# A change to a kernel

A Trainium2 kernel in raw Bass. Each change is traced through the code before it is run; then its result is given, and at the end why.

## The inputs

The reference program's inputs, by name, type and shape:

~~~text
L0_attn_x: float32 [32, 256, 128]
L0_attn_w_qkv: float32 [384, 128]
L0_attn_b_qkv: float32 [384]
L0_attn_w1_write: float32 [64, 128]
L0_attn_w2_write: float32 [64, 128]
L0_attn_w1_read: float32 [64, 128]
L0_attn_w2_read: float32 [64, 128]
L0_attn_w_out: float32 [128, 128]
L0_attn_b_out: float32 [128]
L0_attn_decay_logits: float32 [16]
L0_attn_bias_scale: float32 [16]
L0_ffn_Wg: float32 [128, 8]
L0_ffn_W1: float32 [8, 128, 256]
L0_ffn_W2: float32 [8, 128, 256]
L0_ffn_W3: float32 [8, 256, 128]
L0_c: float32 [32, 128]
L0_wmod: float32 [128, 768]
~~~

## The kernel

This version passes the check below. Parts that the changes do not touch are left out, as marked.

~~~python
import concourse.bass as bass
from concourse import mybir
from contextlib import ExitStack
fp32 = mybir.dt.float32
f32r = mybir.dt.float32r
bf16 = mybir.dt.bfloat16
i32 = mybir.dt.int32
u32 = mybir.dt.uint32
ALU = mybir.AluOpType
ACT = mybir.ActivationFunctionType
AX = mybir.AxisListType
P = 128
NB, T, D = 32, 256, 128
H, DH, PD = 16, 8, 4
NT = T // P
E, HF = 8, 256
NS, NM, NR = 6, 14, 6
# ... lines 18 to 26 left out
RAW0 = NS * NM
TOP = NS * NV
SCALE = float(DH) ** -0.5
# ... lines 30 to 33 left out
        self.sem, self.per = sem, per
def wait(eng, signal, batch, k=None):
# ... lines 36 to 52 left out
GROUPS = [(0, 2), (2, 10), (10, 26), (26, NB)]
# ... lines 54 to 58 left out
def live(batch):
    return not isinstance(batch, int) or 0 <= batch < NB
# ... lines 61 to 70 left out
def iterations(engine, body):
    for b in range(-4, NB + 4):
# ... lines 73 to 75 left out
def build(nc, x, w_qkv, b_qkv, w1_write, w2_write, w1_read, w2_read, w_out, b_out,
          decay_logits, bias_scale, Wg, W1, W2, W3, c, wmod, out):
    with ExitStack() as whole:
        def sb(stack, name, shape, dt=fp32):
            return stack.enter_context(nc.sbuf_tensor(name, shape, dt))
        held = []
        def sem(name):
            held.append(nc.alloc_semaphore(name=name))
            return held[-1]
# ... lines 85 to 92 left out
        x_all = sb(whole, "x_all", [P, NB * NT * D])
# ... lines 94 to 101 left out
        w_lo = sb(whole, "w_lo", [P, E, 2 * HF], f32r)
        w3 = sb(whole, "w3", [P, E, 2, D])
        expert_i = sb(whole, "expert_i", [1, TILES + RING], i32)
        row_i = sb(whole, "row_i", [1, TILES], i32)
        xg = nc.dram_tensor("xg", (XROWS, ROW), fp32).ap()
        yab = nc.dram_tensor("yab", (YROWS, D), fp32).ap()
        kq_rows = [nc.dram_tensor(f"kq_rows{n}", (2, TOP, H, T), bf16).ap() for n in range(2)]
        mod_rows = nc.dram_tensor("mod_rows", (NB, D), fp32).ap()
        mod = sb(whole, "mod", [P, 6, NB])
        ident = sb(whole, "ident", [P, P])
        mod_stored, zeros_stored, w_loaded = sem("mod_stored"), sem("zeros_stored"), sem("w_loaded")
# ... lines 113 to 116 left out
        bias_kq = a("bias_kq", [P, 2])
        gate_bias = a("gate_bias", [P, NB])
# ... lines 119 to 121 left out
        decay = a("decay", [P, H, P])
        line_decay = a("line_decay", [6 * H, 2, P])
# ... lines 124 to 127 left out
        ids = a("ids", [P, NB, NT, 2], i32)
        modr = a("modr", [NB, D])
# ... lines 130 to 140 left out
def setup(nc, stack, sem, sb, v):
    x, mod, ident = v["x"], v["mod"], v["ident"]
    w_proj, decay = v["w_proj"], v["decay"]
    with stack:
# ... lines 145 to 148 left out
        c_raw = s("c_raw", [NB, D])
        wmod_sb = s("wmod_sb", [P, 6 * D])
        bout = s("bout", [P, 1]); bias_qkv = s("bias_qkv", [P, 3 * D]); bias_v = s("bias_v", [P, 1]); bias_out = s("bias_out", [P, 1])
        bscale = s("bscale", [P, H]); zero_rows = s("zero_rows", [P, P], bf16)
        bias_turned = s("bias_turned", [P, 2, D]); log_rep = s("log_rep", [P, 6, H])
        logit = s("logit", [P, H])
        az = s("az", [P, H]); ez = s("ez", [P, H]); lz = s("lz", [P, H]); lam = s("lam", [P, H]); lam2 = s("lam2", [P, H])
        silu_c = s("silu_c", [P, NB])
        dist_i = s("dist_i", [P, P], i32); dist = s("dist", [P, P])
        steps_i = s("steps_i", [P, 2, P], i32); line_log = s("line_log", [6 * H, 1])
        e_i = s("e_i", [P, E], i32); eb_i = s("eb_i", [P, E], i32); ec_i = s("ec_i", [P, E], i32); no_i = s("no_i", [1, TILES], i32)
        tri0 = s("tri0", [P, P]); tri1 = s("tri1", [P, P])
        mask0 = s("mask0", [P, P]); mask1 = s("mask1", [P, P])
        ga_abs = s("ga_abs", [P, 2, NB]); ga_sign = s("ga_sign", [P, 2, NB]); ga_two = s("ga_two", [P, 2, NB])
        tA = stack.enter_context(nc.psum_tensor("tA", [P, 512], fp32))
        tB = stack.enter_context(nc.psum_tensor("tB", [P, 512], fp32))
        tC = stack.enter_context(nc.psum_tensor("tC", [P, 512], fp32))
        tD = stack.enter_context(nc.psum_tensor("tD", [P, 512], fp32))
        ld_w, ld_c, ld_v, ld_x, ld_d = (sem(n) for n in ("ld_w", "ld_c", "ld_v", "ld_x", "ld_d"))
# ... lines 168 to 174 stand in the diff
            @block.sync
            def _(sp):
                sp.dma_start(wq_raw[:], v["w_qkv"].rearrange("(m p) d -> p m d", p=P)).then_inc(ld_w, 16)
                for n, w in enumerate(("w1_write", "w1_read", "w2_write", "w2_read")):
                    sp.dma_start(wl_raw[:, n, :], v[w]).then_inc(ld_w, 16)
                sp.dma_start(wo_raw[:], v["w_out"]).then_inc(ld_w, 16)
# ... lines 181 to 190 stand in the diff
                n = [0]
                def step(ins):
                    ins.then_inc(pool_step, 1)
                    n[0] += 1
                    pool.wait_ge(pool_step, n[0])
                step(nc.gpsimd.memset(ident[:], 0.0))
                nc.gpsimd.affine_select(out=ident[:], in_=ident[:], compare_op=ALU.not_equal, fill=1.0, base=0,
                                        pattern=[[-1, P]], channel_multiplier=1).then_inc(ident_ok, 1)
                step(nc.gpsimd.iota(dist_i[:], pattern=[[1, P]], base=0, channel_multiplier=-1))
                nc.gpsimd.tensor_scalar(dist[:], dist_i[:], 0.0, None, ALU.max)
                step(nc.gpsimd.iota(steps_i[:, 0, :], pattern=[[-1, P]], base=P, channel_multiplier=0))
                step(nc.gpsimd.iota(steps_i[:, 1, :], pattern=[[1, P]], base=0, channel_multiplier=0))
                nc.gpsimd.tensor_copy(v["line_decay"][:], steps_i[0:6 * H]).then_inc(cols_ok, 1)
                step(nc.gpsimd.iota(e_i[:], pattern=[[1, E]], base=0, channel_multiplier=0))
# ... lines 205 to 208 left out
                nc.gpsimd.iota(v["ids"][:], pattern=[[NT, NB], [1, NT], [NB * T, 2]], base=0, channel_multiplier=NB * NT)
                nc.gpsimd.iota(eb_i[:], pattern=[[CAP, E]], base=0, channel_multiplier=0)
                nc.gpsimd.iota(no_i[:], pattern=[[1, TILES]], base=0, channel_multiplier=0)
                nc.gpsimd.memset(tri0[:], 1.0)
                step(nc.gpsimd.iota(ec_i[:], pattern=[[CAP, E]], base=0, channel_multiplier=1))
# ... lines 214 to 216 left out
                step(nc.gpsimd.affine_select(out=tri1[:], in_=tri0[:], compare_op=ALU.is_gt, fill=0.0, base=0,
                                             pattern=[[1, P]], channel_multiplier=-1))
                nc.gpsimd.tensor_copy(v["trib"][:], tri1[:])
                step(nc.gpsimd.memset(v["pads"][:], 0.0))
                step(nc.gpsimd.iota(v["pads"][:, :, D:D + 1].bitcast(i32), pattern=[[P, 16], [0, 1]], base=2 * NB * T,
                                    channel_multiplier=1))
                step(nc.gpsimd.memset(mask0[:], 0.0))
                step(nc.gpsimd.affine_select(out=mask1[:], in_=mask0[:], compare_op=ALU.is_ge, fill=MASK, base=0,
                                             pattern=[[-1, P]], channel_multiplier=1))
# ... lines 226 to 247 stand in the diff
                pe.wait_ge(ld_c, 16 * 2)
                nc.tensor.transpose(tC[:, 256:256 + NB], c_raw[:], ident[0:NB, 0:NB]).then_inc(cT_ok, 1)
                pe.wait_ge(ld_w, 16 * 6)
                for m in range(3):
                    nc.tensor.transpose(tA[:, m * P:(m + 1) * P], wq_raw[:, m, :], ident[:])
                nc.tensor.transpose(tA[:, 3 * P:4 * P], wo_raw[:], ident[:])
# ... lines 254 to 274 stand in the diff
                act.dma_start(wmod_sb[:], v["wmod"]).then_inc(ld_c, 16)
                act.dma_start(logit[:], v["decay_logits"].rearrange("(a n) -> a n", a=1).broadcast_to([P, H])).then_inc(ld_d, 16)
                act.dma_start(bscale[:], v["bias_scale"].rearrange("(a n) -> a n", a=1).broadcast_to([P, H])).then_inc(ld_v, 16)
                act.dma_start(bias_qkv[:], v["b_qkv"].rearrange("(a n) -> a n", a=1).broadcast_to([P, 3 * D])).then_inc(ld_v, 16)
                act.dma_start(bout[:], v["b_out"].rearrange("(p a) -> p a", a=1)).then_inc(ld_v, 16)
                act.dma_start(v["wg_sb"][:], v["Wg"]).then_inc(ld_v, 16)
                act.wait_ge(cT_ok, 1)
                nc.scalar.activation(silu_c[:], tC[:, 256:256 + NB], ACT.Silu).then_inc(silu_ok, 1)
                act.wait_ge(az_ok, 1)
# ... lines 284 to 298 stand in the diff
                def step(ins):
                    ins.then_inc(dve_step, 1)
                    n[0] += 1
                    dve.wait_ge(dve_step, n[0])
                for par in range(2):
                    nc.vector.memset(v["QF"][par].rearrange("p h t -> p (h t)").bitcast(u32), 0)
                dve.wait_ge(ld_d, 16)
                step(nc.vector.tensor_scalar(lam2[:], logit[:], -1.0, None, ALU.mult))
# ... lines 307 to 309 left out
                by_dim = lambda t: t.rearrange("p (h d) -> p d h", d=DH)
                nc.vector.tensor_copy(w_proj[:, 0:P].rearrange("p (d h) -> p d h", d=DH), by_dim(tA[:, P:2 * P]))
                nc.vector.tensor_scalar(w_proj[:, P:2 * P].rearrange("p (d h) -> p d h", d=DH), by_dim(tA[:, 0:P]), SCALE, None, ALU.mult)
                nc.vector.tensor_copy(w_proj[:, 2 * P:3 * P], tA[:, 2 * P:3 * P])
                nc.vector.tensor_copy(v["w_outT"][:], tA[:, 3 * P:4 * P])
                for n4 in range(4):
                    nc.vector.tensor_copy(w_proj[:, 384 + 64 * n4:448 + 64 * n4].rearrange("p (i h) -> p i h", i=PD),
                                          tB[:, 64 * n4:64 * n4 + 64].rearrange("p (h i) -> p i h", i=PD))
                dve.wait_ge(ld_v, 64)
                nc.vector.memset(v["line_scale"][:, 0:NT, :], 1.0)
                nc.vector.tensor_copy(v["line_scale"][:, NT:2 * NT, :], bscale[:].unsqueeze(1).broadcast_to([P, NT, H]))
                dve.wait_ge(ln_ok, 1)
                step(nc.vector.scalar_tensor_tensor(out=lam[:], in0=lam2[:], scalar=0.0, in1=lz[:], op0=ALU.max, op1=ALU.add))
                step(nc.vector.tensor_scalar(ez[:], lam[:], -1.0, None, ALU.mult))
# ... lines 324 to 340 stand in the diff
                    nc.vector.tensor_scalar(mod[:, m, :], mod[:, m, :], 1.0, None, ALU.add)
                gates = mod[:, 2:6:3, :]
                nc.vector.tensor_scalar(ga_sign[:], gates, 0.0, 2.0, ALU.is_ge, ALU.mult)
                step(nc.vector.tensor_scalar(ga_two[:], gates, -1.0, None, ALU.mult))
                step(nc.vector.tensor_tensor(ga_abs[:], ga_two[:], gates, ALU.max))
# ... lines 346 to 351 stand in the diff
    x_all, mod, ident = v["x_all"], v["mod"], v["ident"]
    run, onesb, trib, xg, kq_rows = v["run"], v["onesb"], v["trib"], v["xg"], v["kq_rows"]
    w_proj, w_outT, bias_kq, decay = v["w_proj"], v["w_outT"], v["bias_kq"], v["decay"]
    causal, identb = v["causal"], v["identb"]
    KT2 = 2 * NT
    with stack.enter_context(ExitStack()):
        a = lambda name, shape, dt=fp32: sb(stack, name, shape, dt)
# ... lines 359 to 362 left out
        line_part = a("line_part", [6 * H, 3, 3 * T], bf16)
# ... lines 364 to 376 left out
        st1 = a("st1", [P, 2, NT, 6]); mv1 = a("mv1", [P, NB, NT, 2])
        nm1, nb1, ve1, rs1 = (a(n, [P, NB, NT]) for n in ("nm1", "nb1", "ve1", "rs1"))
# ... lines 379 to 411 left out
        is_past = by_tile(decay)
# ... lines 413 to 415 left out
        w_hi, w_lo, expert_i, row_i, pads = v["w_hi"], v["w_lo"], v["expert_i"], v["row_i"], v["pads"]
# ... lines 417 to 427 left out
        line_decayed, line_high, line_rested, line_mid, line_low = (
            signal(n) for n in ("line_decayed", "line_high", "line_rested", "line_mid", "line_low"))
# ... lines 430 to 432 left out
        peak_step, peaked = signal("peak_step", 4), signal("peaked", 2)
        peak_split = signal("peak_split", 4)
        peak_loaded = [signal(f"peak_loaded{n}", 16) for n in range(2)]
        inc_ready, weighed = signal("inc_ready", 8), signal("weighed", 8)
        sc_ready, added, exped, pv_ready = (signal(n, 8) for n in ("sc_ready", "added", "exped", "pv_ready"))
        head_out = signal("head_out", 2)
        recip = signal("recip", 2)
# ... lines 440 to 445 stand in the diff
            sem(n) for n in ("counted", "table_step", "pads_known", "padded", "w_high"))
        flat = cross[:].rearrange("p k x -> p (k x)")
        triple = 3 * H
        cross_first = flat[:, 0:16 * triple].rearrange("p (k x) -> p k x", k=2)[:, :, 0:6 * triple] \
            .rearrange("p k (t x) -> p k t x", t=NT)[:, :, :, 0:triple].rearrange("p k t (r h) -> p k t r h", h=H)
        cross_last = flat[:, triple:13 * triple].rearrange("p (k x) -> p k x", k=2) \
# ... lines 452 to 462 left out
        with nc.Block() as block:
            @block.sync
            def _(sp):
                def hold(signal, batch, k=None):
                    wait(sp, signal, batch, k)
                    settle(sp, sp_settled)
                def slots(par, kq, rows):
                    if rows == "raw":
                        return kq_rows[par][kq, RAW0:TOP].rearrange("(s r) h t -> (r h) s t", s=NS)
                    main = kq_rows[par][kq, 0:RAW0].rearrange("(s r) h t -> r h s t", s=NS)
                    main = main[0:DH] if rows == "dims" else main[DH:NM]
                    return main.rearrange("r h s t -> (r h) s t")
                def spread(dst, parts, kq, done):
                    for s0, count, part in COMP_K if kq == 0 else COMP_Q:
                        src = parts[:, part:part + 1].broadcast_to([parts.shape[0], count, parts.shape[2]]) if kq == 0 else parts[:, 0:count]
                        sp.dma_start(dst[:, s0:s0 + count], src).then_inc(done, 16)
                def store_dims(jb, par):
                    hold(dim_low, jb)
                    for kq in range(2):
                        spread(slots(par, kq, "dims"), dim_part[:, :, kq], kq, dims_stored.sem)
                def store_lines(jb, par):
                    hold(line_low, jb)
                    for kq in range(2):
                        half = slice(kq * P, kq * P + P)
                        spread(slots(par, kq, "raw"), line_part[:, :, kq * T:(kq + 1) * T], kq, lines_stored.sem)
                        spread(slots(par, kq, "decayed")[:, :, half], line_part[:, :, 2 * T + kq * P:2 * T + (kq + 1) * P], kq, lines_stored.sem)
                def load_rows(jb, par, half):
# ... lines 490 to 494 left out
                    for quarter in (2 * half, 2 * half + 1):
                        heads = slice(4 * quarter, 4 * quarter + 4)
                        done = rows_loaded[quarter].sem
                        sp.dma_start(KT[par][0:TOP, heads, :], kq_rows[par][0, :, heads, :]).then_inc(done, 16)
                        sp.dma_start(QF[par][0:RAW0, heads, :], kq_rows[par][1, 0:RAW0, heads, :]).then_inc(done, 16)
                        sp.dma_start(QI[par][RAW0:TOP, heads, :], kq_rows[par][1, RAW0:TOP, heads, :]).then_inc(done, 16)
                def load_peaks(jb, par, half):
                    hold(used[f"max{half}"], jb)
                    sp.dma_start(QF[par][TOP:TOP + 3, 8 * half:8 * half + 8, :], peakT[half][:]).then_inc(peak_loaded[half].sem, 16)
                def body(b, par):
                    if live(b):
                        load_peaks(b, par, 1)
                    if live(b + 1):
                        load_rows(b + 1, 1 - par, 1)
                    if live(b + 2):
                        store_lines(b + 2, par)
                    if live(b + 1):
                        load_peaks(b + 1, 1 - par, 0)
                    if live(b + 2):
# ... lines 514 to 519 stand in the diff
                iterations(sp, body)
                sp.dma_start(xg[E * CAP:XROWS, :].rearrange("(n p) d -> p n d", p=P), pads[:, 8:16, :]).then_inc(padded, 16)
                sp.wait_ge(pads_known, 1)
                pad(sp, mybir.EngineType.SP, range(0, 4))
                sp.wait_ge(padded, 16 * (E + 1))
            @block.tensor
            def _(pe):
# ... lines 527 to 535 left out
                def scores(b, par, p):
# ... lines 537 to 539 left out
                    for n in range(2):
# ... lines 541 to 543 left out
                        last = nc.tensor.matmul(diagonal(sc, n), causal[:], identb[:].unsqueeze(1).broadcast_to([P, 2, P]),
                                                start=False, stop=True)
                    last.then_inc(sc_ready.sem, 1)
                def prescores(b, par, p):
# ... lines 548 to 550 left out
                    for n in range(2):
# ... lines 552 to 554 left out
                        last = nc.tensor.matmul(diagonal(pre, n), identb[:], causal[:].unsqueeze(1).broadcast_to([P, 2, P]),
# ... lines 556 to 571 left out
                def job(n, b, par):
# ... lines 573 to 579 left out
                    if name == "norm":
                        wait(pe, normed, jb)
                        for t in range(NT):
                            last = nc.tensor.transpose(B[:, t * P:(t + 1) * P], xhat[:, t, :], ident[:])
                    elif name == "kq":
# ... lines 585 to 596 left out
                    elif name == "lineT":
                        wait(pe, line_turn, jb)
                        for k in range(KT2):
                            last = nc.tensor.transpose(B[0:6 * H, k * P:(k + 1) * P], line_tok[:, k].rearrange("p c h -> p (c h)"),
                                                       ident[:])
# ... lines 602 to 612 left out
                    elif name[:-1] == "head":
                        wait(pe, head_out, jb, int(name[-1]) + 1)
                        for t in range(NT):
                            for quad in range(2):
                                last = nc.tensor.transpose(B[:, (2 * t + quad) * P:(2 * t + quad + 1) * P],
                                                           headT[:, quad * T + t * P:quad * T + (t + 1) * P], ident[:])
                    elif name == "attnT":
                        wait(pe, used["head1"], jb)
                        for t in range(NT):
                            last = nc.tensor.transpose(B[:, t * P:(t + 1) * P], attn[:, t, :], ident[:])
# ... lines 623 to 625 left out
                    elif name == "res":
                        wait(pe, used["out"], jb)
                        settle(pe, pe_settled)
                        for t in range(NT):
                            blk = slice(t * P, (t + 1) * P)
                            nc.tensor.matmul(B[:, blk], ident[:], x_all[:, span(jb * T + t * P, P)], start=True, stop=False)
                            last = nc.tensor.matmul(B[:, blk], yT[:, blk], ident[:], start=False, stop=True)
                    elif name == "norm2":
                        wait(pe, normed2, jb)
                        for t in range(NT):
                            last = nc.tensor.transpose(B[:, t * P:(t + 1) * P], xhat2[:, t, :], ident[:])
                    elif name == "back":
                        wait(pe, used["norm2"], jb)
                        for t in range(NT):
                            last = nc.tensor.transpose(B[:, t * P:(t + 1) * P], h2T[:, t * P:(t + 1) * P], ident[:])
                    elif name == "rank":
# ... lines 642 to 646 left out
                        nc.tensor.matmul(B[:, 0:NT * E].rearrange("p (t e) -> p t e", t=NT), ident[:],
                                         v["ebase"][:].unsqueeze(1).broadcast_to([P, NT, E]), start=False, stop=False)
                        last = nc.tensor.matmul(B[:, 0:NT * E].rearrange("p (t e) -> p t e", t=NT), onesb[:],
                                                run[:].unsqueeze(1).broadcast_to([P, NT, E]), start=False, stop=True)
# ... lines 651 to 678 left out
                def jobs(b, par, p, place):
                    for n, (slot, where, _, _, _) in enumerate(JOBS):
# ... lines 681 to 684 left out
                wait(pe, run_added, NB - 1)
                wait(pe, maxed, NB - 1)
                nc.tensor.matmul(pre[:, 0, 0:E], onesb[:], run[:], start=True, stop=True).then_inc(counted, 1)
            @block.vector
            def _(dve):
                def body(b, par):
                    for p in range(8):
                        if p == 0 and live(b) and not live(b - 1):
                            weigh(b, 0)
                        if live(b):
# ... lines 695 to 697 left out
                            nc.vector.tensor_tensor(diag, diag, tt[p % 2][:], ALU.add).then_inc(added.sem, 1)
# ... lines 699 to 716 left out
                        if b == NB + 1:
                            weights_rest(p)
                def weights_rest(e):
                    dve.wait_ge(w_high, e + 1)
                    nc.vector.tensor_tensor(w_lo[:, e, :], w_lo[:, e, :].bitcast(fp32), w_hi[:, e, :].bitcast(fp32), ALU.subtract)
                def bank_copies(b, p):
                    if p == 3 and live(b - 3):
                        jb = b - 3
                        wait(dve, ready["rank"], jb)
                        wait(dve, slots_ready, jb - 1)
                        B = bank[BANK["rank"]]
                        nc.vector.tensor_tensor(
# ... lines 729 to 734 stand in the diff
                        tt[p % 2][:], inc[:], decay[:, 2 * p:2 * p + 2, :].unsqueeze(2).broadcast_to([P, 2, NT, P]),
                        ALU.mult).then_inc(weighed.sem, 1)
                def first_stats(batches):
                    for jb in batches:
                        wait(dve, var, jb - 2)
                        for t in range(NT):
# ... lines 741 to 746 left out
                def extras(b, par, p):
                    if p == 0 and live(b - 3):
                        jb = b - 3
                        wait(dve, route_step, jb, 2)
                        nc.vector.tensor_tensor(
                            hot[:], v["iota8"][:].unsqueeze(1).unsqueeze(1).broadcast_to([P, NT, 2, E]),
                            topi[:, :, 0:2].unsqueeze(3).broadcast_to([P, NT, 2, E]), ALU.is_equal)\
# ... lines 754 to 772 left out
                    if p == 4 and live(b + 3):
# ... lines 774 to 779 left out
                        nc.vector.tensor_scalar(norm_half[:], norm_sq[:], 1e-24, -0.5, ALU.max, ALU.mult).then_inc(clamped.sem, 1)
                    if p == 3 and live(b - 3):
# ... lines 782 to 788 left out
                        nc.vector.tensor_scalar(eg1[:], egap[:], 1.0, None, ALU.add).then_inc(route_step.sem, 1)
# ... lines 790 to 792 left out
                        for t in range(NT):
                            last = nc.vector.tensor_scalar(mine[:, t, 1, D + 1:D + 2], egap[:, t:t + 1], mine[:, t, 0, D + 1:D + 2], None, ALU.mult)
# ... lines 795 to 822 left out
                def heads_norm(jb, half):
# ... lines 824 to 826 left out
                    nc.vector.reciprocal(rden[:], B[:, :, :, DH]).then_inc(recip.sem, 1)
# ... lines 828 to 830 left out
                    nc.vector.tensor_tensor(
                        attn[:, :, 64 * half:64 * half + 64].rearrange("p t (q d) -> p t q d", d=DH), B[:, :, :, 0:DH],
                        rden[:].unsqueeze(3).broadcast_to([P, NT, 8, DH]), ALU.mult).then_inc(used[f"head{half}"].sem, 1)
# ... lines 834 to 839 left out
                def step(ins):
                    ins.then_inc(table_step, 1)
                    n[0] += 1
                    dve.wait_ge(table_step, n[0])
# ... lines 844 to 846 left out
                step(nc.vector.memset(expert_i[:], 0))
                dve.wait_ge(counted, 1)
                nc.vector.tensor_tensor(pad_at[:], pre[:, 0, 0:E], v["ecol"][:], ALU.add).then_inc(pads_known, 1)
                step(nc.vector.tensor_scalar(count_i[:], pre[0:1, 0, 0:E], float(P - 1), None, ALU.add))
                step(nc.vector.tensor_scalar(tiles_i[:], count_i[:], 7, None, ALU.logical_shift_right))
# ... lines 852 to 867 left out
            def _(act):
                def evacuate(name, jb, par):
# ... lines 870 to 872 left out
                    if name == "norm":
                        wait(act, ready["v"], jb - 2)
                        nc.scalar.activation(hT[par][:, 1:T + 1], B[:, 0:T], ACT.Identity, bias=mod[:, 0, one(jb)],
                                             scale=mod[:, 1, one(jb)]).then_inc(done, 1)
# ... lines 877 to 882 left out
                    elif name == "lineT":
                        wait(act, line_low, jb - 1)
                        nc.scalar.activation(line_val[:, 0:2 * T], B[0:6 * H, :], ACT.Copy).then_inc(done, 1)
                    elif name == "lines":
                        wait(act, outered, jb - 1)
                        nc.scalar.activation(lines[:], B[:, :].rearrange("p (t s i) -> p s t i", t=NT, s=4), ACT.Copy).then_inc(done, 1)
                    elif name == "v":
                        wait(act, pv_ready, jb - 2)
                        nc.scalar.activation(VP[par][:, :, :, 0:DH], B[:, 0:T].rearrange("p (t h d) -> p t h d", t=NT, d=DH),
                                             ACT.Copy).then_inc(done, 1)
                    elif name[:-1] == "max":
                        half = int(name[-1])
                        wait(act, peak_loaded[half], jb - 1)
                        nc.scalar.activation(peakT[half][:], B[0:24, 0:T], ACT.Copy, scale=-1.0).then_inc(done, 1)
                    elif name == "res":
                        nc.scalar.activation(x_all[:, span(jb * T, T)], B[:, 0:T], ACT.Copy).then_inc(done, 1)
                    elif name == "attnT":
                        nc.scalar.activation(attnT[:], B[:, 0:T], ACT.Copy).then_inc(done, 1)
                    elif name == "out":
                        wait(act, ready["res"], jb - 1)
                        nc.scalar.activation(yT[:], B[:, 0:T], ACT.Identity, bias=v["gate_bias"][:, one(jb)],
                                             scale=mod[:, 2, one(jb)]).then_inc(done, 1)
                    elif name == "norm2":
                        wait(act, ready["back"], jb - 1)
                        nc.scalar.activation(h2T[:], B[:, 0:T], ACT.Identity, bias=mod[:, 3, one(jb)],
                                             scale=mod[:, 4, one(jb)]).then_inc(done, 1)
                    elif name == "back":
                        wait(act, scattered, jb - 2)
                        nc.scalar.activation(stage[par][:, :, :, 0:D], B[:, 0:T].rearrange("p (t d) -> p t d", t=NT).unsqueeze(2)
                                             .broadcast_to([P, NT, 2, D]), ACT.Copy).then_inc(done, 1)
# ... lines 913 to 917 left out
                def exponentials(b, p):
                    wait(act, added, b, p + 1)
                    wait(act, pv_ready, b, p - 3)
                    nc.scalar.activation(PT[p % 4][:], sc[:, :, 0:3 * P], ACT.Exp).then_inc(exped.sem, 1)
                def heads_out(jb, half):
                    wait(act, pv_ready, jb, 4 * half + 4)
                    wait(act, ready[f"head{1 - half}"], jb if half else jb - 1)
                    nc.scalar.activation(headT[:], pv[:, :, :].rearrange("p q t -> p (q t)"),
                                         ACT.Copy).then_inc(head_out.sem, 1)
                def body(b, par):
                    for p in range(8):
# ... lines 929 to 942 left out
                        if p == 0 and live(b + 2):
                            wait(act, line_decayed, b + 2)
                            wait(act, lines_stored, b + 1)
                            nc.scalar.activation(line_part[:, 0, :], line_val[:], ACT.Copy).then_inc(line_high.sem, 1)
                        if p == 2 and live(b + 2):
                            wait(act, line_rested, b + 2)
                            nc.scalar.activation(line_part[:, 1, :], line_rest[:], ACT.Copy).then_inc(line_mid.sem, 1)
# ... lines 950 to 952 left out
                        if p == 2 and live(b - 3):
                            wait(act, route_step, b - 3, 1)
                            wait(act, probs, b - 4)
                            for t in range(NT):
                                last = nc.scalar.activation(egap[:, t:t + 1], top[:, t, 0:1], ACT.Exp, bias=top[:, t, 1:2], scale=-1.0)
                            last.then_inc(gap_exp.sem, 1)
                        if p == 3 and live(b + 3):
                            wait(act, used["kq"], b + 3)
                            wait(act, dims_stored, b + 2)
                            nc.scalar.activation(dim_part[:, 0], dim_val[:], ACT.Copy).then_inc(dim_high.sem, 1)
                        if p == 4 and live(b - 2):
                            evacuate("norm2", b - 2, par)
                        if p == 5 and live(b + 3):
                            wait(act, clamped, b + 3)
                            nc.scalar.activation(norm_ln[:], norm_half[:], ACT.Ln, scale=-2.0).then_inc(logged.sem, 1)
                            wait(act, logged, b + 3)
                            wait(act, newton_step, b + 2)
                            nc.scalar.activation(root[:], norm_ln[:], ACT.Exp, scale=-0.5).then_inc(rooted.sem, 1)
                            wait(act, rooted, b + 3)
                            nc.scalar.activation(newton[0][:], root[:], ACT.Square).then_inc(root_squared.sem, 1)
                        if p == 7 and live(b + 3):
                            wait(act, dim_rested, b + 3)
                            nc.scalar.activation(dim_part[:, 1], dim_rest[:], ACT.Copy).then_inc(dim_mid.sem, 1)
                        if p == 7 and live(b + 4):
                            group = [n for n, (lo, hi) in enumerate(GROUPS) if lo <= b + 4 < hi][0]
                            wait(act, shift, group)
                            normalise(b + 4, rs1[:, b + 4], nb1[:, b + 4], xhat, ready["norm"], normed)
                        if b == NB:
                            weights_first(p)
                def weights_first(e):
                    if e == 0:
                        act.wait_ge(v["w_loaded"], 16 * 3)
                        wait(act, sc_ready, NB - 1)
                        wait(act, pre_ready, NB - 1)
                    nc.scalar.activation(w_hi[:, e, :], w_lo[:, e, :].bitcast(fp32), ACT.Copy).then_inc(w_high, 1)
                def normalise(jb, rs, nb, xhat, read, done):
                    wait(act, read, jb - 1)
                    settle(act, act_settled)
                    for t in range(NT):
                        last = nc.scalar.activation(xhat[:, t, :], x_all[:, span(jb * T + t * D, D)], ACT.Identity,
                                                    bias=nb[:, t:t + 1], scale=rs[:, t:t + 1])
# ... lines 994 to 1000 left out
            def _(pool):
                def body(b, par):
                    for p in range(8):
# ... lines 1004 to 1027 left out
                        if p == 5 and live(b + 3):
                            line_values(b + 3)
                            wait(pool, dim_high, b + 3)
                            nc.gpsimd.tensor_tensor(dim_rest[:], dim_val[:], dim_part[:, 0], ALU.subtract).then_inc(dim_rested.sem, 1)
                        if p == 6 and live(b - 3):
                            scatter(b - 3, 1 - par, 2)
                        if p == 7 and live(b - 3):
# ... lines 1035 to 1040 stand in the diff
                            wait(pool, dim_mid, b + 3)
                            nc.gpsimd.tensor_tensor(dim_part[:, 2], dim_rest[:], dim_part[:, 1], ALU.subtract).then_inc(dim_low.sem, 1)
                def first_inverse(group):
                    lo, hi = GROUPS[group]
                    wait(pool, var, hi - 1)
                    nc.gpsimd.tensor_scalar(ve1[:, lo:hi], mv1[:, lo:hi, :, 1], EPS, None, ALU.add).then_inc(norm_step.sem, 1)
                    nc.gpsimd.tensor_scalar(nm1[:, lo:hi], mv1[:, lo:hi, :, 0], -1.0, None, ALU.mult).then_inc(norm_step.sem, 1)
                    wait(pool, norm_step, group)
                    nc.gpsimd.tensor_tensor(rs1[:, lo:hi], ve1[:, lo:hi], v["neg_half"][:, 0:1].unsqueeze(2).broadcast_to([P, hi - lo, NT]),
                                            ALU.pow).then_inc(rstd.sem, 1)
                    wait(pool, rstd, group)
                    nc.gpsimd.tensor_tensor(nb1[:, lo:hi], nm1[:, lo:hi], rs1[:, lo:hi], ALU.mult).then_inc(shift.sem, 1)
                def inverse_std(jb, var, mv, ve, nm, stepped, rs, done, nb, shift, last_read):
                    wait(pool, var, jb)
                    settle(pool, pool_settled)
                    nc.gpsimd.tensor_scalar(ve[:], mv[:, :, 1], EPS, None, ALU.add).then_inc(stepped.sem, 1)
                    nc.gpsimd.tensor_scalar(nm[:], mv[:, :, 0], -1.0, None, ALU.mult).then_inc(stepped.sem, 1)
# ... lines 1058 to 1061 left out
                    nc.gpsimd.tensor_tensor(nb[:], nm[:], rs[:], ALU.mult).then_inc(shift.sem, 1)
# ... lines 1063 to 1081 left out
                def count_run(jb):
                    wait(pool, ready["rank"], jb)
                    nc.gpsimd.tensor_tensor(run[:], run[:], hot_sum[:, 0, :], ALU.add).then_inc(run_half.sem, 1)
                    wait(pool, run_half, jb)
                    nc.gpsimd.tensor_tensor(run[:], run[:], hot_sum[:, 1, :], ALU.add).then_inc(run_added.sem, 1)
# ... lines 1087 to 1097 left out
                def outer_products(jb):
# ... lines 1099 to 1101 left out
                    for n in range(2):
                        p1 = lines[:, n].rearrange("p t (i h) -> p t i h", h=H)
                        p2 = lines[:, 2 + n].rearrange("p t (j h) -> p t j h", h=H)
                        for t in range(NT):
                            last = nc.gpsimd.tensor_tensor(
                                outer[:, NT * n + t].rearrange("p (i j) h -> p i j h", i=PD),
                                p1[:, t].unsqueeze(2).broadcast_to([P, PD, PD, H]), p2[:, t].unsqueeze(1).broadcast_to([P, PD, PD, H]),
                                ALU.mult)
                    last.then_inc(outered.sem, 1)
                def crosses(jb):
# ... lines 1112 to 1116 left out
                    for r, (f0, f1) in enumerate(((11, 14), (13, 7), (6, 9))):
                        last = nc.gpsimd.tensor_tensor(cross_last[:, :, :, r, :], by_kind[:, :, :, f0, :], by_kind[:, :, :, f1, :], ALU.subtract)
                    last.then_inc(crossed.sem, 1)
                def line_values(jb):
                    wait(pool, root_squared, jb)
                    a0, a1 = newton
                    nc.gpsimd.tensor_tensor(a1[:], a0[:], norm_half[:], ALU.mult).then_inc(newton_step.sem, 1)
                    wait(pool, newton_step, jb, 1)
                    nc.gpsimd.tensor_tensor(a0[:], a1[:], three_halves[:].unsqueeze(2).broadcast_to([P, KT2, H]), ALU.add)\
                      .then_inc(newton_step.sem, 1)
                    wait(pool, newton_step, jb, 2)
                    nc.gpsimd.tensor_tensor(a1[:], a0[:], root[:], ALU.mult).then_inc(newton_step.sem, 1)
                    wait(pool, newton_step, jb, 3)
                    nc.gpsimd.tensor_tensor(a0[:], a1[:], v["line_scale"][:], ALU.mult).then_inc(newton_step.sem, 1)
                    wait(pool, newton_step, jb, 4)
                    wait(pool, ready["lineT"], jb - 1)
                    nc.gpsimd.tensor_tensor(line_tok[:].rearrange("p (k t) r h -> p k t r h", k=2),
                                            cross_all.rearrange("p k t (r h) -> p k t r h", h=H),
                                            a0[:].rearrange("p (k t) h -> p k t h", k=2).unsqueeze(3).broadcast_to([P, 2, NT, 6, H]), ALU.mult)\
                      .then_inc(line_turn.sem, 1)
                def decayed(jb):
                    wait(pool, used["lineT"], jb)
                    nc.gpsimd.tensor_tensor(
                        line_val[:, 2 * T:3 * T].rearrange("p (n k) -> p n k", n=2),
                        line_val[:, 0:2 * T].rearrange("p (n k) -> p n k", n=4)[:, 0:4:3, :],
                        v["line_decay"][:], ALU.mult).then_inc(line_decayed.sem, 1)
                pool.wait_ge(init, 1)
                iterations(pool, body)
                wait(pool, scattered, NB - 1)
def experts(nc, whole, sb, sem, signal, v):
    H2 = 2 * HF
    x_all, xg, yab = v["x_all"], v["xg"], v["yab"]
    ident, w_hi, w_lo, w3, expert_i, row_i = v["ident"], v["w_hi"], v["w_lo"], v["w3"], v["expert_i"], v["row_i"]
    QN = NB * NT // 4
    with whole.enter_context(ExitStack()) as stack:
        a = lambda name, shape, dt=fp32: sb(stack, name, shape, dt)
        gate_row = a("gate_row", [P, NB, D])
# ... lines 1154 to 1198 left out
        with nc.Block() as block:
            @block.sync
            def _(sp):
                def body(i, count):
                    for r in range(count):
                        row, = known(mybir.EngineType.SP, row_i, one(tile_at(i, r)), XROWS - P)
                        if not (isinstance(i, int) and i == 0):
                            wait(sp, y_sent[r % 8], i - 1, 16 * (r // 8 + 1))
                        sp.dma_start(xt[r][:], xg[span(row, P), :]).then_inc(x_loaded[r].sem, 16)
                tiles(sp, body)
                for n in range(8):
                    sp.wait_ge(y_sent[n].sem, 16 * (TILES // 8))
                for o in range(8):
                    sp.dma_start(ya[o // 2][:, eighth(o)], yab_rows[0, :, o * QN // 2:(o + 1) * QN // 2]).then_inc(y_loaded[o], 16)
                for c in range(16):
                    q, n = quarter(c)
                    wait(sp, summed, c)
                    sp.dma_start(outd[:, 2 * c:2 * c + 2], ya[q][:, n].rearrange("p (b t) d -> p b t d", t=NT)).then_inc(stored, 16)
                sp.wait_ge(stored, 16 * 16)
            @block.tensor
            def _(pe):
                def turn_x(i, r):
                    wait(pe, x_loaded[r % RING], i + r // RING)
                    wait(pe, x_low, i, r - 1)
                    nc.tensor.transpose(xT[r % 2][:, 0:P], xt[r % RING][:, 0:D], ident[:]).then_inc(x_turned.sem, 1)
# ... lines 1224 to 1274 left out
            def _(act):
                nc.scalar.preload_act_table(ACT.Silu)
                def x_first(i, r):
                    wait(act, x_turned, i, r + 1)
                    nc.scalar.activation(x_hi[r % 2][:], xT[r % 2][:, 0:P], ACT.Copy).then_inc(x_high.sem, 1)
                def body(i, count):
                    for r in range(count):
# ... lines 1282 to 1288 left out
                        if (i, r) == (1, 0):
                            act.dma_start(gate_row[:].rearrange("p b d -> p (b d)"),
                                          v["mod_rows"].unsqueeze(0).broadcast_to([P, NB, D])).then_inc(gates_loaded, 16)
                def keep_h(i, r):
                    wait(act, h_turned, i, r + 1)
                    wait(act, y_ready, i, r - 1)
                    nc.scalar.activation(hidT[r % 2][:], hT[r % 2][:, 0:HF], ACT.Copy).then_inc(h_kept.sem, 1)
# ... lines 1296 to 1304 left out
            def _(dve):
# ... lines 1306 to 1317 left out
                def body(i, count):
                    for r in range(count):
                        wait(dve, silued, i, r + 1)
                        wait(dve, h_turned, i, r - 1)
                        nc.vector.tensor_tensor(hid[r % 2][:], silu[r % 2][:], up[r % 2][:, HF:H2], ALU.mult).then_inc(hidden.sem, 1)
# ... lines 1323 to 1332 left out
                def gate(c):
# ... lines 1334 to 1338 left out
                    else:
                        dve.wait_ge(y_loaded[c // 2], 32)
                        nc.vector.tensor_tensor(ya[q][:, n], ya[q][:, n], yb[q][:, n], ALU.add).then_inc(added.sem, 1)
                        wait(dve, added, c // 4)
                        total = mine
                    nc.vector.tensor_tensor(mine, total, gate_row[:, 2 * c:2 * c + 2].unsqueeze(2).broadcast_to([P, 2, NT, D]),
                                            ALU.mult).then_inc(gated.sem, 1)
                def add_x(c):
                    q, n = quarter(c)
                    wait(dve, gated, c)
                    nc.vector.tensor_tensor(ya[q][:, n], ya[q][:, n], x_all[:, c * 512:(c + 1) * 512].rearrange("p (n d) -> p n d", d=D),
                                            ALU.add).then_inc(summed.sem, 1)
# ... lines 1351 to 1380 left out
~~~

## The check

Each version is built for the chip and then run in the instruction-level simulator with its race detector on. The run must end, and the outputs must be finite and agree with the reference within bounds. A version can fail by a data race, a semaphore race, a deadlock, NaN or inf, wrong values, a read of memory that it has not written, or a refusal by the build. The simulator fills memory that was never written with NaN and refuses most reads of bytes that still belong to an earlier tile. The race detector takes semaphore waits and drains, with what follows from them, as order. Queue order serves between TensorE's matmuls and transposes, except in the row-tile case below; on another engine it does not order a compute instruction's write after an earlier compute instruction's read, whatever the distance. It also counts as data races, when nothing orders them, two engines on one PSUM bank and 32-partition quadrant, reads included; two matmuls from different row tiles of one tiling mode into one bank and quadrant; and two Pool instructions in which different Q7 cores both read or both write the same 16 partitions, the cores being counted from each operand's start partition. A wait on an engine's compute instruction covers its earlier compute instructions. Most reads of SBUF or PSUM bytes last written under another tensor's name are refused, padding included.

## Change 1, to the kernel above

~~~diff
--- before.py
+++ after.py
@@ -168,7 +168,8 @@
         pool_step, ident_ok, cols_ok = (sem(n) for n in ("pool_step", "ident_ok", "cols_ok"))
         wT_ok, cT_ok, silu_ok, mod_ok = (sem(n) for n in ("wT_ok", "cT_ok", "silu_ok", "mod_ok"))
         az_ok, ln_ok, arg_ok, exp_ok = (sem(n) for n in ("az_ok", "ln_ok", "arg_ok", "exp_ok"))
-        dve_step, act_step, setup_done = sem("dve_step"), sem("act_step"), sem("setup_done")
+        dve_step, act_step = sem("dve_step"), sem("act_step")
+        zeros_ok = sem("zeros_ok")
         gates_ok, rows_ok, columns_ok, out_bias_ok = sem("gates_ok"), sem("rows_ok"), sem("columns_ok"), sem("out_bias_ok")
         xd = x.rearrange("b (t p) d -> p (b t) d", p=P)
         with nc.Block() as block:
@@ -181,10 +182,6 @@
                 for n in range(8):
                     k = NB * NT // 8
                     sp.dma_start(v["x_all"][:, n * k * D:(n + 1) * k * D].rearrange("p (n d) -> p n d", d=D), xd[:, n * k:(n + 1) * k, :]).then_inc(ld_x, 16)
-                w_raw = v["w_lo"][:].bitcast(fp32).rearrange("p e (n h) -> p e n h", n=2)
-                for n, w in enumerate(("W1", "W2")):
-                    sp.dma_start(w_raw[:, :, n, :], v[w].rearrange("e p h -> p e h")).then_inc(v["w_loaded"], 16)
-                sp.dma_start(v["w3"][:], v["W3"].rearrange("e (m p) d -> p e m d", p=P)).then_inc(v["w_loaded"], 16)
                 sp.wait_ge(ld_x, 128)
             @block.gpsimd
             def _(pool):
@@ -226,22 +223,13 @@
                 nc.gpsimd.tensor_copy(v["causal"][:], mask1[:])
                 nc.gpsimd.wait_ge(ident_ok, 1)
                 step(nc.gpsimd.tensor_copy(v["identb"][:], ident[:]))
-                step(nc.gpsimd.memset(zero_rows[:], 0.0))
-                for par in range(2):
-                    for kq, half in ((0, 1), (1, 0)):
-                        main = v["kq_rows"][par][kq, 0:RAW0].rearrange("(s r) h t -> r h s t", s=NS)[DH:NM]
-                        pool.dma_start(main.rearrange("r h s t -> (r h) s t")[:, :, half * P:half * P + P],
-                                       zero_rows[0:6 * H].unsqueeze(1).broadcast_to([6 * H, NS, P])).then_inc(v["zeros_stored"], 16)
+                nc.gpsimd.memset(zero_rows[:], 0.0).then_inc(zeros_ok, 1)
                 ones_pair = 0x3F803F80
                 step(nc.gpsimd.memset(v["QI"][1][:].rearrange("p h t -> p (h t)").bitcast(u32), 0))
                 for m in range(2):
                     step(nc.gpsimd.memset(v["KT"][m][96:P].rearrange("p h t -> p (h t)").bitcast(u32), ones_pair))
                     step(nc.gpsimd.memset(v["VP"][m][:], 0.0))
                     step(nc.gpsimd.memset(v["VP"][m][:, :, :, DH:DH + 1], 1.0))
-                pool.wait_ge(exp_ok, 1)
-                nc.gpsimd.affine_select(out=decay[:], in_=decay[:], compare_op=ALU.is_gt, fill=0.0, base=0,
-                                        pattern=[[0, H], [1, P]], channel_multiplier=-1).then_inc(setup_done, 1)
-                pool.wait_ge(setup_done, 1)
             @block.tensor
             def _(pe):
                 pe.wait_ge(ident_ok, 1)
@@ -254,21 +242,21 @@
                 for n in range(4):
                     last = nc.tensor.transpose(tB[:, n * 64:(n + 1) * 64], wl_raw[:, n, :], ident[0:64, 0:64])
                 last.then_inc(wT_ok, 1)
+                pe.wait_ge(silu_ok, 1)
+                for m in range(6):
+                    last = nc.tensor.matmul(tC[:, m * NB:(m + 1) * NB], wmod_sb[:, m * D:(m + 1) * D], silu_c[:],
+                                            start=True, stop=True)
+                last.then_inc(mod_ok, 1)
                 pe.wait_ge(az_ok, 2)
                 for n in range(2):
                     nc.tensor.matmul(tD[:, n:n + 1], bias_turned[:, n], ident[:, 0:1], start=True, stop=True)
                 nc.tensor.matmul(tD[:, 2:3], bias_qkv[:, 2 * D:3 * D], ident[:, 0:1], start=True, stop=True)
                 nc.tensor.matmul(tD[0:6 * H, 3:4], log_rep[:].rearrange("p c h -> p (c h)"), ident[:, 0:1],
                                  start=True, stop=True).then_inc(columns_ok, 1)
+                pe.wait_ge(gates_ok, 1)
+                nc.tensor.transpose(tA[0:NB, 0:D], mod[:, 5, :], ident[:]).then_inc(rows_ok, 1)
                 pe.wait_ge(columns_ok, 2)
                 nc.tensor.matmul(tD[:, 4:5], v["w_outT"][:], bias_v[:], start=True, stop=True).then_inc(out_bias_ok, 1)
-                pe.wait_ge(silu_ok, 1)
-                for m in range(6):
-                    last = nc.tensor.matmul(tC[:, m * NB:(m + 1) * NB], wmod_sb[:, m * D:(m + 1) * D], silu_c[:],
-                                            start=True, stop=True)
-                last.then_inc(mod_ok, 1)
-                pe.wait_ge(gates_ok, 1)
-                nc.tensor.transpose(tA[0:NB, 0:D], mod[:, 5, :], ident[:]).then_inc(rows_ok, 1)
             @block.scalar
             def _(act):
                 act.dma_start(c_raw[:], v["c"]).then_inc(ld_c, 16)
@@ -284,15 +272,22 @@
                 nc.scalar.activation(ez[:], az[:], ACT.Exp, scale=-1.0).then_inc(act_step, 1)
                 act.wait_ge(act_step, 1)
                 nc.scalar.activation(lz[:], ez[:], ACT.Ln, bias=1.0).then_inc(ln_ok, 1)
-                act.wait_ge(arg_ok, 1)
-                nc.scalar.activation(v["line_decay"][:], v["line_decay"][:], ACT.Exp, scale=line_log[:]).then_inc(act_step, 1)
-                nc.scalar.activation(decay[:], decay[:], ACT.Exp).then_inc(exp_ok, 1)
+                act.wait_ge(zeros_ok, 1)
+                for par in range(2):
+                    for kq, half in ((0, 1), (1, 0)):
+                        main = v["kq_rows"][par][kq, 0:RAW0].rearrange("(s r) h t -> r h s t", s=NS)[DH:NM]
+                        act.dma_start(main.rearrange("r h s t -> (r h) s t")[:, :, half * P:half * P + P],
+                                      zero_rows[0:6 * H].unsqueeze(1).broadcast_to([6 * H, NS, P])).then_inc(v["zeros_stored"], 16)
                 act.wait_ge(ld_v, 64)
                 act.wait_ge(rows_ok, 1)
-                nc.scalar.activation(v["modr"][:], tA[0:NB, 0:D], ACT.Copy)\
-                  .then_inc(act_step, 1)
-                act.wait_ge(act_step, 3)
+                nc.scalar.activation(v["modr"][:], tA[0:NB, 0:D], ACT.Copy).then_inc(act_step, 1)
+                act.wait_ge(act_step, 2)
                 act.dma_start(v["mod_rows"], v["modr"][:]).then_inc(v["mod_stored"], 16)
+                act.wait_ge(columns_ok, 2)
+                nc.scalar.activation(v["line_decay"][:], v["line_decay"][:], ACT.Exp, scale=line_log[:])
+                act.wait_ge(arg_ok, 1)
+                nc.scalar.activation(decay[:], decay[:], ACT.Exp).then_inc(exp_ok, 1)
+                act.wait_ge(exp_ok, 1)
             @block.vector
             def _(dve):
                 n = [0]
@@ -324,17 +319,6 @@
                 for m in range(2):
                     nc.vector.tensor_copy(bias_turned[:, m].rearrange("p (d h) -> p d h", d=DH), by_dim(bias_qkv[:, (1 - m) * D:(2 - m) * D]))
                 nc.vector.tensor_copy(log_rep[:], ez[:].unsqueeze(1).broadcast_to([P, 6, H])).then_inc(az_ok, 1)
-                dve.wait_ge(cols_ok, 1)
-                dve.wait_ge(columns_ok, 1)
-                nc.vector.tensor_copy(line_log[:], tD[0:6 * H, 3:4])
-                nc.vector.tensor_copy(v["bias_kq"][:, 0:1], tD[:, 0:1])
-                nc.vector.tensor_scalar(v["bias_kq"][:, 1:2], tD[:, 1:2], SCALE, None, ALU.mult)
-                nc.vector.tensor_copy(bias_v[:], tD[:, 2:3]).then_inc(columns_ok, 1)
-                dve.wait_ge(out_bias_ok, 1)
-                step(nc.vector.tensor_tensor(bias_out[:], tD[:, 4:5], bout[:], ALU.add))
-                for h in range(H):
-                    last = nc.vector.tensor_scalar(decay[:, h, :], dist[:], ez[:, h:h + 1], None, ALU.mult)
-                last.then_inc(arg_ok, 1)
                 dve.wait_ge(mod_ok, 1)
                 step(nc.vector.tensor_copy(mod[:], tC[:, 0:6 * NB].rearrange("p (m b) -> p m b", b=NB)))
                 for m in (1, 4):
@@ -346,6 +330,17 @@
                 step(nc.vector.tensor_scalar(ga_two[:], ga_abs[:], 0.25, None, ALU.max))
                 step(nc.vector.tensor_scalar(ga_abs[:], ga_sign[:], 1.0, None, ALU.subtract))
                 nc.vector.tensor_tensor(gates, ga_abs[:], ga_two[:], ALU.mult).then_inc(gates_ok, 1)
+                dve.wait_ge(cols_ok, 1)
+                dve.wait_ge(columns_ok, 1)
+                nc.vector.tensor_copy(line_log[:], tD[0:6 * H, 3:4])
+                nc.vector.tensor_copy(v["bias_kq"][:, 0:1], tD[:, 0:1])
+                nc.vector.tensor_scalar(v["bias_kq"][:, 1:2], tD[:, 1:2], SCALE, None, ALU.mult)
+                nc.vector.tensor_copy(bias_v[:], tD[:, 2:3]).then_inc(columns_ok, 1)
+                for h in range(H):
+                    last = nc.vector.tensor_scalar(decay[:, h, :], dist[:], ez[:, h:h + 1], None, ALU.mult)
+                last.then_inc(arg_ok, 1)
+                dve.wait_ge(out_bias_ok, 1)
+                step(nc.vector.tensor_tensor(bias_out[:], tD[:, 4:5], bout[:], ALU.add))
                 dve.wait_ge(gates_ok, 1)
                 step(nc.vector.tensor_scalar(v["gate_bias"][:], mod[:, 2, :], bias_out[:], None, ALU.mult))
 def attend(nc, whole, stack, sb, sem, signal, v):
@@ -440,6 +435,7 @@
         route_step = signal("route_step", 5)
         gap_exp, probs, hot_added, slots_ready, run_added = (
             signal(n) for n in ("gap_exp", "probs", "hot_added", "slots_ready", "run_added"))
+        decay_cut = sem("decay_cut")
         numbered, run_half = signal("numbered"), signal("run_half")
         scattered = signal("scattered", 64)
         counted, table_step, pads_known, padded, w_high = (
@@ -514,6 +510,10 @@
                         load_rows(b + 2, par, 0)
                     if live(b + 3):
                         store_dims(b + 3, 1 - par)
+                w_raw = v["w_lo"][:].bitcast(fp32).rearrange("p e (n h) -> p e n h", n=2)
+                for n, w in enumerate(("W1", "W2")):
+                    sp.dma_start(w_raw[:, :, n, :], v[w].rearrange("e p h -> p e h")).then_inc(v["w_loaded"], 16)
+                sp.dma_start(v["w3"][:], v["W3"].rearrange("e (m p) d -> p e m d", p=P)).then_inc(v["w_loaded"], 16)
                 sp.wait_ge(v["mod_stored"], 16)
                 sp.wait_ge(v["zeros_stored"], 16 * 4)
                 sp.wait_ge(init, 1)
@@ -729,6 +729,8 @@
                             slot_pick[:], hot[:], B[:, 0:NT * E].rearrange("p (t e) -> p t e", t=NT).unsqueeze(2)
                             .broadcast_to([P, NT, 2, E]), ALU.mult).then_inc(used["rank"].sem, 1)
                 def weigh(b, p):
+                    if (b, p) == (0, 0):
+                        dve.wait_ge(decay_cut, 1)
                     wait(dve, inc_ready, b, p + 1)
                     wait(dve, added, b, p - 1)
                     nc.vector.tensor_tensor(
@@ -1035,6 +1037,9 @@
                             scatter(b - 3, 1 - par, 3)
                         if b < 0 and p == 7:
                             first_inverse(b + 4)
+                        if (b, p) == (-4, 7):
+                            nc.gpsimd.affine_select(out=decay[:], in_=decay[:], compare_op=ALU.is_gt, fill=0.0, base=0,
+                                                    pattern=[[0, H], [1, P]], channel_multiplier=-1).then_inc(decay_cut, 1)
                         if p == 7 and live(b - 2):
                             number(b - 2, par)
                         if p == 7 and live(b + 3):
~~~

### Trace

1. Hunks, in order.
 - Setup semaphores: `setup_done` goes, `zeros_ok` comes.
 - Setup SP: three weight DMAs into `w_lo` and `w3` leave, with their `w_loaded` increments.
 - Setup Pool: `zero_rows` memset now increments `zeros_ok`; four zero-store DMAs, the `exp_ok` wait and the `decay` cut leave.
 - Setup PE: six `tC` matmuls move ahead of the `tD` group; the `tA` transpose of `mod[:, 5, :]` moves ahead of the `tD[:, 4:5]` matmul.
 - Setup ACT: the zero stores arrive; `modr` moves before the two Exp activations; `act_step` wait 3 becomes 2; a closing `exp_ok` wait.
 - Setup DVE: the `tD` copies and `decay` products move after the gates; `bias_out` moves last.
 - Attend: `decay_cut` is made; SP gets the weight DMAs; DVE waits in `weigh`; Pool cuts `decay` at (-4, 7).

2. Do the setup waits form a cycle?
 - PE: `ident_ok`, `ld_c`, cT, `ld_w`, `wT_ok`, then `silu_ok`. ACT gives `silu_ok` after `cT_ok`, which PE signalled earlier. PE then gives `mod_ok` and waits `az_ok` 2.
 - ACT after silu: `az_ok` 1, ez, `ln_ok`, `zeros_ok` (Pool, whose printed path needs none of the others' signals after `ident_ok`), the DMAs, then `rows_ok`.
 - DVE: `ln_ok`, the printed `log_rep` copy raises `az_ok` to 2, then `mod_ok`, gates, `gates_ok`, then `columns_ok` 1.
 - PE after `az_ok` 2 signals `columns_ok`, takes `gates_ok`, gives `rows_ok`, waits `columns_ok` 2, gives `out_bias_ok`.
 - DVE's second `columns_ok` needs only PE's first; ACT then gets `columns_ok` 2 and `arg_ok`. DVE ends on `out_bias_ok`.
 Every wait has a supplier whose own waits come earlier in this list, so no cycle appears.

3. Are the PSUM banks shared safely? `tC`: ACT reads columns 256 to 287 for silu, and PE's matmuls on columns 0 to 191 wait `silu_ok`; DVE reads after `mod_ok`. `tA`: DVE's `w_proj` and `w_outT` copies precede the gates on DVE, and the transpose waits `gates_ok`, which covers them; ACT reads after `rows_ok`. `tD`: DVE's last column read is `bias_v`, which raises `columns_ok` to 2, and PE writes `tD[:, 4:5]` only after that. DVE reads it after `out_bias_ok`. Each pair of engines on a bank has a wait between them.

4. Does `start=True` in `tD` or `tC` spoil earlier columns? The Trainium skill's PSUM page states that `first_mm` clears bits, not data. Each group is one matmul, so finished columns stand.

5. Are the moved PE operands ready? `wmod_sb`: `pe.wait_ge(ld_c, 16 * 2)` stands earlier. `silu_c`: `silu_ok`. `bias_qkv`: DVE waited `ld_v` 64 before raising `az_ok` to 2. `mod[:, 5, :]`: the last gates instruction writes slots 2 and 5 (`2:6:3`) and carries `gates_ok`. `w_outT` and `bias_v` come before `columns_ok` 2 on DVE.

6. ACT's Exp on `line_decay` no longer waits `arg_ok`. It needs `line_log` and the Pool copy. `line_log` is written two instructions before `bias_v` on DVE, whose increment makes `columns_ok` 2. DVE took `cols_ok` before that, so the Pool copy follows too. The activation carries no increment, but `exp_ok` on the next one, waited by ACT itself, covers it. Then `decay`: `arg_ok` sits on the sixteenth product, h = 15. `dist` is written on Pool ahead of the `cols_ok` instruction, and DVE waits `cols_ok` before the products.

7. Do the counts of `act_step` fit? ez gives 1, `modr` gives 2, and the wait before the `mod_rows` DMA is 2. Line_decay's old increment is gone. `columns_ok` is raised by PE, then by DVE after DVE has waited for PE's; a wait for 2 needs both and a wait for 1 can be met only by PE's. No ambiguity.

8. Zero stores on ACT. Source `zero_rows[0:96]` as [96, 6, 128] bf16, destination the same shape: 6 rows by 16 heads, 6 slots, 128 columns. No cast and no accumulate, so the DMA page's cast and accumulate limits for HWDGE do not bite. `zeros_ok` orders the memset before the read. Four DMAs give 64, matching `sp.wait_ge(v["zeros_stored"], 16 * 4)`, which SP takes before any store in `iterations`. Pool's memset lost its `step`, yet later steps wait on later Pool instructions, and nothing on Pool reads `zero_rows`.

9. `zero_rows` lives on the setup stack: can an attend buffer overwrite it while the DMA reads? No wait on `zeros_stored` stood inside setup before, nor does one now; the first is SP's in attend. Allocation is unchanged in order and size, and the set of instructions after that wait is the same. The issue point is now later, though followed by the `modr` and Exp chain before ACT can leave. The lines giving `init` and many of attend's tensors are left out. This remains a small residue.

10. Weight DMAs in attend. `w_lo` and `w3` are allocated on `whole`, not on the setup stack. First printed reader of `w_lo` is `weights_first`, at b = 32, p = 0, behind `act.wait_ge(v["w_loaded"], 16 * 3)`; three DMAs give 48. DVE's `weights_rest` rewrites `w_lo` only after `w_high`. The DMAs are unconditional and wait for nothing, so SP cannot hang there.

11. The cut of `decay`. Writer before: ACT's Exp in setup, which ACT waited itself before the block ended. Pool's affine_select is in place on SBUF, [128, 16, 128], partition 0 start. It runs once, after `first_inverse(0)`, which waits `var` of batch 1 from DVE's early statistics, not on `weigh`. For b = -3 and later the tuple test is false.
 Reader: `weigh(0, 0)` runs at p = 0 of b = 0, since `live(-1)` is false, and begins with `dve.wait_ge(decay_cut, 1)`. Later trips, say b = 16 or b = 31 at p = 7, follow on DVE behind that one wait. So no DVE read of `decay` from `weigh` precedes the cut.

12. Does another reader escape? `is_past = by_tile(decay)` is a view whose uses are left out. A DVE use at b = 0 after the first `weigh` is covered by the same wait; a use on another engine or at b below 0 cannot be checked here. The view's place in `attend` suggests a use on DVE, behind the wait.

13. Can Pool reach (-4, 7) before DVE needs it? Pool's trip -4 precedes trip 0, and DVE's wait falls at trip 0; Pool's trip -4 work depends on statistics that DVE issues ahead. No cycle on the printed lines.

14. DVE's end: `bias_out` is stepped, and `gate_bias` follows `gates_ok`, stepped too, so setup's DVE writes finish before it leaves. Semaphores grow by one.

15. Weighing: nothing printed fails. The riskiest new access is Pool's late write of `decay` against DVE's `weigh`, closed by `dve.wait_ge(decay_cut, 1)`. The residues are the uses of `is_past` and the reuse of `zero_rows`. The forecast is that the version passes.

Verdict before the run: it passes the check (chance of passing: 84 in 100).

### Result

The version failed with a data race.

~~~text
RaceCondition: Single-core race (core 0)
WRITE(line_part) without proper synchronization with prior op READ(zero_rows) that updates zeros_stored to 64, but this WRITE only waited on zeros_stored >= 0. The prior op is SDMA packets on HWDGE queue of Activation (qActDynamicHW) engines 0,1,2,3,4,5,6,7,8,9,10,11,12,13,14,15 (#10 on engine 0).
Prior Instruction I-178 : ACT DMACopy out=[dt.bfloat16@kq_rows1_set+524288:[[256, 96], [57344, 6], [1, 128]]] in=[dt.bfloat16@zero_rows_set:[[128, 96], [0, 6], [1, 128]]] queue=qActDynamicHW mode=Copy oob_is_err=True cce_op=AluOpType.bypass single_packet=False ant_dge_precooked=True  update:S[zeros_stored]+=16
Current Instruction I-15411 : ACT Activation wait:S[line_rested]>=1 out=[dt.bfloat16@line_part_set+768:[[2304, 96], [1, 768]]] in=[dt.float32@line_rest_set:[[768, 96], [1, 768]], 0, 1, 0] func=ActivationFunctionType.Copy  update:S[line_mid]++1
~~~

## Trying a fix

Step 9 left this reuse open. I-178 is the fourth ACT zero store, bringing `zeros_stored` to 4 x 16 = 64. I-15411 writes `line_part[:, 1, :]`: offset 768 is T x 3, at p = 2 of b = -2. Its wait is on `line_rested`, none on `zeros_stored`, hence ">= 0". `line_part` reuses the bytes of `zero_rows` once setup's stack closes. Moving the stores to `act.dma_start` set it off: ACT waits only for `zeros_ok`, which guards the source's memset, not the DMA's read. SP's wait for 64 comes in attend and reaches ACT first through `dims_stored` at p = 3, too late. The read can be made to end before setup does; one ACT wait for 64 there covers any reuser.

~~~diff
--- before.py
+++ after.py
@@ -289,4 +289,5 @@
                 nc.scalar.activation(decay[:], decay[:], ACT.Exp).then_inc(exp_ok, 1)
                 act.wait_ge(exp_ok, 1)
+                act.wait_ge(v["zeros_stored"], 16 * 4)
             @block.vector
             def _(dve):
~~~

ACT now holds all four completions before leaving setup, so its write to `line_part` follows every read of `zero_rows`. The stores are issued by ACT itself earlier, behind `zeros_ok`, and 64 is their full total, so neither deadlock nor an ambiguous count arises. SP's later wait stays valid. No space changes. The remaining risk is a second fault hidden so far, chiefly a left-out use of `is_past` ahead of the late cut of `decay`. Chance of passing: 86 in 100.

The patched version passed the check.

The run confirms that waiting for all four stores in setup removes the race; the patched version was not run on a chip. The patch cures the fault and gives up overlap of the stores with attend's start. A wait before ACT's first `line_part` write would serve that write. That it "covers any reuser" rests on how setup's block ends, which is not printed; "reaches ACT first" holds for printed lines alone.

## Why change 1 failed

The deciding rule is in the Trainium skill's DMA page: the full completion count shows that a DMA has landed, and the issue of a DMA by ACT does not hold ACT's later compute writes behind the DMA's read. The passing kernel issued these DMAs from Pool with no printed wait on ACT; what protected it is not printed, so the claim that moving the stores to ACT set the race off is inferred. On a chip the order is equally missing, and a late read would put non-zero data in `kq_rows`; the long gap makes that unlikely (not run).

The trace in hindsight. Step 9 asked the right question and let it go as "a small residue". It leaned on "the set of instructions after that wait is the same", although the wait stands on SP and attend's writers include other engines. It also took comfort in "the `modr` and Exp chain", which is issue order and not DMA completion.

The printed code was enough to look for an order: ACT's write after `line_rested` shows no wait that leads back to the stores. Step 8's total of 64 is right, but matching SP's wait does not by itself order ACT.

Step 15 named Pool's late write of `decay` as the riskiest access, but the run failed on the reuse of `zero_rows`. Step 12 inferred the use of `is_past` from its place, which closes nothing. Step 6 miscounts: `line_log` is written three instructions before `bias_v`, with the two `bias_kq` writes between them; its conclusion stands.

To carry over. When a DMA that reads a temporary is added or moves to another issuing engine, find, for each later write of the reused bytes, an order after the DMA's reads. The usual one is a wait chain back to its full completion count. A later packet's write in the same ring also comes after an earlier packet's read, but this serves only if each reused byte is read and written on the same ring. A wait on some third engine serves only if a further wait or a barrier carries it to the writer.
